# A change to a kernel

A Trainium2 kernel in raw Bass. Each change is traced through the code before it is run; then its result is given, and at the end why.

## The inputs

From the reference program:

~~~python
kernel_name = 'mk_flamingo_gated_d1_seqx_r4_c9df8a'
~~~

The reference program's inputs, by name, type and shape:

~~~text
x: float32 [16, 128, 1024]
ctx_4096: float32 [16, 128, 1024]
g_xattn: float32 [1]
g_ffn: float32 [1]
L0_xattn_Wq: float32 [1024, 1024]
L0_xattn_bq: float32 [1024]
L0_xattn_Wk: float32 [1024, 1024]
L0_xattn_bk: float32 [1024]
L0_xattn_Wv: float32 [1024, 1024]
L0_xattn_bv: float32 [1024]
L0_xattn_interference: float32 [16, 4, 4]
L0_xattn_amp: float32 [1]
L0_xattn_Wo: float32 [1024, 1024]
L0_xattn_bo: float32 [1024]
L0_ffn_W_org: float32 [1024, 1024]
L0_ffn_lora_down: float32 [8, 1024, 64]
L0_ffn_lora_up: float32 [8, 64, 1024]
L0_ffn_lora_keys: float32 [8, 128]
L0_ffn_Wq: float32 [128, 1024]
~~~

## The kernel

This version passes the check below. Parts that the changes do not touch are left out, as marked.

~~~python
from contextlib import ExitStack
import concourse.bass as bass
from concourse import mybir
F32 = mybir.dt.float32
F32R = mybir.dt.float32r
ALU = mybir.AluOpType
ACT = mybir.ActivationFunctionType
AX = mybir.AxisListType
P = 128
EPS = 1e-5
class Job:
    def __init__(self, pe, dve, act=None, reads=0, pe_wait=None, act_wait=None, dve_wait=None,
                 act_pre=None, dve_pre=None, passed=None,
                 alone=False):
        self.pe, self.dve, self.act, self.reads = pe, dve, act, reads
        self.pe_wait, self.act_wait, self.dve_wait = pe_wait, act_wait, dve_wait
        self.act_pre, self.dve_pre, self.passed, self.alone = act_pre, dve_pre, passed, alone
class Line:
    def __init__(self, banks, filled, scaled, emptied):
        self.banks, self.jobs = banks, []
        self.filled, self.scaled, self.emptied = filled, scaled, emptied
    def add(self, job):
        self.jobs.append(job)
        return len(self.jobs)
    def bank(self, n):
        return self.banks[n % len(self.banks)]
    def last_use(self, i):
        return max(n for n, job in enumerate(self.jobs) if job.pe and n % len(self.banks) == i) + 1
    def wait_filled(self, eng, end):
        eng.wait_ge(self.filled, sum(1 for job in self.jobs[:end] if job.pe))
    def run_tensor(self, pe, start=0, end=None):
        ring = len(self.banks)
        for n, job in list(enumerate(self.jobs))[start:end]:
            need = max(n + 1 - ring, job.reads, 0)
            if job.pe:
                if need:
                    pe.wait_ge(self.emptied, need)
                if job.pe_wait:
                    job.pe_wait(pe)
                job.pe(self.bank(n)).then_inc(self.filled, 1)
    def run_scalar(self, act, start=0, end=None):
        for n, job in list(enumerate(self.jobs))[start:end]:
            if job.act_pre:
                job.act_pre(act)
            if job.act:
                if job.pe:
                    self.wait_filled(act, n + 1)
                if job.act_wait:
                    job.act_wait(act)
                job.act(self.bank(n)).then_inc(self.scaled, 1)
    def run_vector(self, dve, start=0, end=None):
        scaled = sum(1 for job in self.jobs[:start] if job.act)
        for n, job in list(enumerate(self.jobs))[start:end]:
            if job.dve_pre:
                job.dve_pre(dve)
            if job.act:
                scaled += 1
                dve.wait_ge(self.scaled, scaled)
            elif job.dve and not job.alone:
                self.wait_filled(dve, n + 1)
            if job.dve_wait:
                job.dve_wait(dve)
            if job.dve:
# ... lines 64 to 70 stand in the diff
    DK = D // (NH * NM)
    HM = NH * NM
    NE, R, _ = lora_up.shape
    NK = w_key.shape[0]
    T = NB * S
    KC = D // P
    GB = 4
    NG = NB // GB
    GT = GB * S
    HALF = 512
    LC = NE * R // P
    STACK = 3 * DK
    ROWS = 2 * STACK
    ALL = ROWS + 2
    OCT = P // DK
    NOCT = HM // OCT
    PAIRS = HM // 2
    assert S == P and OCT == 8 and T % GT == 0
    x_t = x.rearrange("b s d -> (b s) d")
    out_t = out.rearrange("b s d -> (b s) d")
    k_rows = nc.dram_tensor("k_rows", (NB, NOCT, 2, STACK, 4 * P), F32, kind="Internal").ap()
    q_rows = nc.dram_tensor("q_rows", (NB, NOCT, 2, STACK, 4 * P), F32, kind="Internal").ap()
# ... lines 93 to 95 left out
    with top:
        def sem(name):
            return top.enter_context(nc.semaphore(name))
        def sb(name, shape, dt=F32, stack=top):
            return stack.enter_context(nc.sbuf_tensor(name, shape, dt))
        def arriving(name, rows, before=0):
            with ExitStack() as overlaid:
                if before:
                    sb(f"{name}_before", [P, before], stack=overlaid)
                tile = sb(name, [P, rows, D], stack=overlaid)
            return [tile[:, j, :] for j in range(rows)]
        banks = [top.enter_context(nc.psum_tensor(f"bank{i}", [P, HALF], F32)) for i in range(8)]
        ident = sb("ident", [P, P])
# ... lines 109 to 111 left out
        s_const = sem("s_const")
        s_chain = sem("s_chain")
        chain = [0]
        def link(ins):
            chain[0] += 1
            ins.then_inc(s_chain, 1)
            nc.vector.wait_ge(s_chain, chain[0])
        def split_hi(hi, bank_ap, **kw):
            return nc.scalar.activation(hi, bank_ap, ACT.Copy, **kw)
        def split_lo(lo, bank_ap, hi):
            return nc.vector.tensor_tensor(lo, bank_ap, hi.bitcast(F32), ALU.subtract)
# ... lines 123 to 135 left out
        def half_place(place, i, width):
            part = place[:, i * KC // 2:(i + 1) * KC // 2, :]
            return part.rearrange("p a (b c) -> p (a b) c", c=width)
        tin = arriving("tin", 2)
# ... lines 140 to 151 left out
        KQ, EARLY, AHEAD, LATE = 8, 4, 4, 4
        s_kq = [sem(f"s_kq{i}") for i in range(KQ)]
        def load_kq(sp, o, k_tile, q_tile, landed):
# ... lines 155 to 157 left out
            sp.dma_start(k_tile[0:ROWS].rearrange("r p t -> r (p t)").bitcast(F32), k_flat).then_inc(landed, 16)
            for a in range(2):
                rows = slice(a * STACK, (a + 1) * STACK)
                sp.dma_start(q_tile[rows, a].rearrange("r p t -> r (p t)").bitcast(F32), q_flat[rows, :]).then_inc(landed, 16)
# ... lines 162 to 170 left out
        NRAW = 3
        raw = [sb(f"raw{i}", [P, D], F32, proj) for i in range(NRAW)]
        s_raw = [sem(f"s_raw{i}") for i in range(NRAW)]
        amp_col = sb("amp_col", [P, 1], stack=proj)
        s_pairs, s_qmix = sem("s_pairs"), sem("s_qmix")
        s_qraw = [sem(f"s_qraw{i}") for i in range(KC)]
        s_tin = [sem(f"s_tin{i}") for i in range(2)]
        s_third, s_fourth = sem("s_third"), sem("s_fourth")
# ... lines 179 to 183 left out
            key_stage.append(tuple(sb(f"stage_{n}{i}", [P, GT], F32R, proj) for n in ("hi", "lo")))
# ... lines 185 to 187 left out
        flat_out = [v[:].rearrange("p q a d -> p (q a d)") for v in v_out]
# ... lines 189 to 196 left out
        with ExitStack() as st, nc.Block() as block:
            same = sb("same", [P, NM], stack=st)
            @block.sync
            def _(sp):
# ... lines 201 to 210 left out
            def _(pool):
# ... lines 212 to 216 left out
            def _(pe):
# ... lines 218 to 221 left out
            def _(dve):
# ... lines 223 to 230 left out
        class RawRing:
# ... lines 232 to 234 left out
            def take(self, src, ahead=0.5):
                slot, n = self.uses % len(self.tiles), self.uses // len(self.tiles) + 1
                free = self.last.get(slot, 0)
                def load(sp):
                    if free:
                        sp.wait_ge(self.line.emptied, free)
                    elif slot in self.guard:
                        self.guard[slot](sp)
                    dst = self.tiles[slot][0:src.shape[0], 0:src.shape[-1]]
                    sp.dma_start(dst, src).then_inc(self.sems[slot], 16)
# ... lines 245 to 248 left out
            def release(self, slot, end):
                self.last[slot] = end
        def mixed_chunk(line, ring, w, c, w_hi, w_lo, reads=0):
            slot, landed = ring.take(w[c * P:(c + 1) * P, :])
            for half in range(2):
# ... lines 254 to 259 left out
                hi, lo = (w[:, 4 * half:4 * half + 4, :] for w in (w_hi, w_lo))
# ... lines 261 to 263 left out
                end = line.add(Job(
                    pe_fn, lambda bank, hi=hi, lo=lo: split_lo(lo, bank[:].rearrange("p (q r) -> p q r", q=4), hi),
                    act=lambda bank, hi=hi: split_hi(hi, bank[:].rearrange("p (q r) -> p q r", q=4)),
                    pe_wait=ready, reads=reads))
            ring.release(slot, end)
            return end
        def split_chunk(line, ring, src, hi, lo, reads=0):
            slot, landed = ring.take(src)
            tile = ring.tiles[slot]
            def free(eng):
                if reads:
                    line.wait_filled(eng, reads)
                landed(eng)
            end = line.add(Job(None, lambda bank: split_lo(lo, tile[:], hi), act=lambda bank: split_hi(hi, tile[:]),
                               act_wait=free, dve_wait=landed))
            ring.release(slot, end)
            return end
        def transpose_jobs(line, tile, wait, hi, lo, sums=None):
            for half in range(2):
                def pe_fn(bank, half=half):
                    for q in range(4):
                        k = 4 * half + q
                        last = nc.tensor.transpose(bank[:, q * P:(q + 1) * P], tile[:, k * P:(k + 1) * P], ident[:])
                    return last
                part = slice(4 * half, 4 * half + 4)
                flat_hi = hi[:, part, :].rearrange("p a b -> p (a b)")
                flat_lo = lo[:, part, :].rearrange("p a b -> p (a b)")
                def empty(bank, part=part, flat_hi=flat_hi, flat_lo=flat_lo):
                    if sums is not None:
                        nc.vector.tensor_reduce(sums[:, part, :], bank[:].rearrange("p (q s) -> p q s", q=4),
                                                AX.X, ALU.add)
                    return split_lo(flat_lo, bank[:], flat_hi)
                end = line.add(Job(pe_fn, empty, act=lambda bank, flat_hi=flat_hi: split_hi(flat_hi, bank[:]),
                                   pe_wait=wait))
            return end
# ... lines 299 to 304 left out
        class LayerNorm:
            def __init__(self, tag, stack):
# ... lines 307 to 309 left out
                self.s_stat, self.s_root, self.s_done = (sem(f"s_ln_{n}_{tag}") for n in ("stat", "root", "done"))
            def vector_stages(self, n, tile, landed):
                def first_half(dve):
                    if n:
                        dve.wait_ge(self.s_done, n)
                    landed(dve)
                    dve.bn_stats(self.stats[:, 0, :], tile[:, 0:HALF])
                def variance(dve):
                    link(dve.bn_stats(self.stats[:, 1, :], tile[:, HALF:D]))
                    link(dve.bn_aggr(self.mv[:], self.stats[:]))
                    dve.tensor_scalar(self.mv[:, 1:2], self.mv[:, 1:2], EPS, None, ALU.add).then_inc(self.s_stat, 1)
                def inverse(dve):
                    dve.wait_ge(self.s_root, n + 1)
                    inverse_root(dve, self.mv[:, 1:2], self.root[:], self.rstd[:], self.tmp[:])
                def normalise(dve):
                    dve.tensor_scalar(tile[:], tile[:], self.mv[:, 0:1], self.rstd[:, 0:1],
                                      ALU.subtract, ALU.mult).then_inc(self.s_done, 1)
                return first_half, variance, inverse, normalise
            def vector_steps(self, n, tile, landed):
                def pre(dve):
                    for stage in self.vector_stages(n, tile, landed):
                        stage(dve)
                return pre
            def scalar_step(self, n):
                def pre(act):
                    act.wait_ge(self.s_stat, n + 1)
                    act.activation(self.root[:], self.mv[:, 1:2], ACT.Sqrt).then_inc(self.s_root, 1)
                return pre
            def done(self, n):
                return lambda eng: eng.wait_ge(self.s_done, n + 1)
        def run_phase(block, line, plan, stores_end=None, begun=0):
            @block.sync
            def _(sp):
                for _, step in sorted(plan, key=lambda e: e[0]):
# ... lines 344 to 347 left out
            def _(pe):
                line.run_tensor(pe, begun)
            @block.scalar
            def _(act):
                line.run_scalar(act, begun)
            @block.vector
            def _(dve):
                line.run_vector(dve, begun)
        def new_line(tag, banks=banks):
            return Line(banks, sem(f"s_filled_{tag}"), sem(f"s_scaled_{tag}"), sem(f"s_emptied_{tag}"))
        attend = top.enter_context(ExitStack())
        block = attend.enter_context(nc.Block())
        with proj, ExitStack() as st:
# ... lines 361 to 365 left out
            s_vraw = [sem(f"s_vraw{i}") for i in range(KC)]
            value_mixed_at = []
            norm = LayerNorm("x", st)
            query_stage = key_stage + [(t[:, 0:GT].bitcast(F32R), t[:, GT:2 * GT].bitcast(F32R)) for t in wq_own[1:]]
            s_stage = [sem(f"s_stage{i}") for i in range(2)]
            s_qstage = [sem(f"s_qstage{i}") for i in range(4)]
            s_vst = [sem(f"s_vst{i}") for i in range(2)]
            s_cleared = sem("s_cleared")
            line, plan = new_line("a"), []
            project_line = line
            def load_rest(sp):
                with nc.allow_non_contiguous_dma(reason="a few hundred small elements"):
                    for n, (tile, landed) in enumerate(((flat_out[1], s_third), (wq_own[0][:], s_fourth))):
                        sp.dma_start(tile, ctx_cols[2 + n]).then_inc(landed, 16)
                    sp.dma_start(pairs[:].rearrange("p m c a h x -> p (m c a h x)"),
                                 query_mix.partition_broadcast(P)).then_inc(s_pairs, 16)
                    sp.dma_start(graw[:, 0:1], g_xattn.partition_broadcast(P)).then_inc(s_gate, 16)
                    sp.dma_start(graw[:, 1:2], g_ffn.partition_broadcast(P)).then_inc(s_gate, 16)
            plan.append((-1.0, load_rest))
            ring = RawRing(line, plan, raw, s_raw, preloaded=NRAW)
            def x_place(g):
                return (cT_hi, cT_lo) if g % 2 == 0 else (odd_hi, odd_lo)
            def key_place(g):
                return x_place(g + 1)
            VALUE_ORDER = [*range(NB - GB, NB), *range(NB - GB)]
            CTX = NB + NB - GB
# ... lines 392 to 407 stand in the diff
                return tin[slot], lambda eng: eng.wait_ge(s_tin[slot], 16 * use)
            def ctx_jobs(n):
                tile, landed = load_input(n)
                b = n % NB
                to_hi, to_lo = key_place(b // GB) if n < NB else (cT_hi, cT_lo)
                for half in range(2):
                    cols = slice(half * HALF, (half + 1) * HALF)
                    part = slice(4 * half, 4 * half + 4)
                    hi = to_hi[:, b % GB, part, :].rearrange("p a b -> p (a b)")
                    lo = to_lo[:, b % GB, part, :].rearrange("p a b -> p (a b)")
                    def free(act, half=half):
                        if half == 0 and n >= NB:
                            line.wait_filled(act, v_end[(b - GB) % NB])
                        elif half == 0 and b >= 2 * GB:
                            line.wait_filled(act, k_end[b // GB - 2])
                        landed(act)
# ... lines 424 to 436 stand in the diff
                eng.dma_start(
                    scratch[g * GB:(g + 1) * GB, c, a, section * DK:(section + 1) * DK, :].rearrange(
                        "b d (p t) -> (d p) b t", t=P),
                    src[a * 64:(a + 1) * 64, :].rearrange("f (b t) -> f b t", t=P).bitcast(F32)
                ).then_inc(stored, 16)
            def projection_job(weight_end, input_end, second_half, hi_in, lo_in, bias, scratch, c, g, lo_section):
                queries = scratch is q_rows
                tiles, sems = (query_stage, s_qstage) if queries else (key_stage, s_stage)
                count = staged["queries" if queries else "keys"]
                staged["queries" if queries else "keys"] += 1
                slot, use = count % len(tiles), count // len(tiles)
                hi, lo = tiles[slot]
                def moving(k):
                    if second_half and k == KC // 2:
                        nc.tensor.wait_ge(line.emptied, second_half)
                    return hi_in[:, :, k, :], lo_in[:, :, k, :]
                def pe_fn(bank):
                    return three_products(
                        bank[:], lambda k: (w0_hi[:, c, k, :], w0_lo[:, c, k, :]),
                        moving, range(KC))
                def stage_free(act):
                    if use:
                        act.wait_ge(sems[slot], 96 * use)
                    elif queries and slot < 2:
                        act.wait_ge(s_stage[slot], 48 * NG * KC)
                    elif queries:
                        act.wait_ge(line.emptied, wq_end[slot - 1])
                job = Job(
                    pe_fn,
                    lambda bank: nc.vector.scalar_tensor_tensor(
                        out=lo[:], in0=bank[:], scalar=bias, in1=hi[:].bitcast(F32), op0=ALU.add, op1=ALU.subtract),
                    act=lambda bank: nc.scalar.activation(hi[:], bank[:], ACT.Identity, bias=bias),
                    reads=max(input_end, weight_end), act_wait=stage_free)
                end = line.add(job)
                def store(eng):
                    eng.wait_ge(project_line.emptied, end)
                    for section in range(3):
                        for a in range(2):
                            store_rows_of(eng, scratch, (hi, lo), sems[slot], g, c, lo_section, section, a)
                if queries and g == NG - 1 and c >= KC - LATE - 2:
                    last_stores.append(store)
                else:
                    plan.append((end + 0.6, store))
                return job
            def k_job(g, c):
                last = t_end[g * GB + GB - 1]
# ... lines 483 to 489 left out
            def v_job(b, half):
                slot, use = half, VALUE_ORDER.index(b)
                gslot = b % GB
                arrived = t_end[b if b >= NB - GB else NB + b]
                cols = slice(half * HALF, (half + 1) * HALF)
# ... lines 495 to 498 left out
                def empty(bank):
# ... lines 500 to 502 left out
                    for a in range(2):
                        last = nc.vector.tensor_tensor(out[:, :, :, a, a * DK:(a + 1) * DK],
# ... lines 505 to 507 left out
                def stage_free(dve):
                    if use:
                        dve.wait_ge(s_vst[slot], 16 * use)
                job = Job(pe_fn, empty, reads=max(arrived, wv_end[KC - 1]), dve_wait=stage_free)
                end = v_end[b] = line.add(job)
                def store(sp):
                    sp.wait_ge(line.emptied, end)
                    width = PAIRS * 32
                    sp.dma_start(v_pad[b * P:(b + 1) * P, half * width:(half + 1) * width],
                                 v_out[slot][:].rearrange("p q a d -> p (q a d)")).then_inc(s_vst[slot], 16)
# ... lines 518 to 520 left out
            def bias_columns():
                def columns(bank):
# ... lines 523 to 532 left out
                return line.add(Job(columns, take_columns, pe_wait=ready))
            def bias_rows():
                for half in range(2):
# ... lines 536 to 540 left out
                    line.add(Job(row, lambda bank, half=half: nc.vector.tensor_copy(
                        bv_row[:, half * HALF:(half + 1) * HALF], bank[:]), pe_wait=lambda pe: pe.wait_ge(s_spread, 1)))
            wk_end, wv_end, wq_end = {}, {}, {}
# ... lines 544 to 548 left out
            def value_chunk(n):
                def free(act):
                    line.wait_filled(act, k_end[NG - 2])
                    act.wait_ge(s_qmix, value_mixed_at[n])
                wv_end[n] = line.add(Job(
                    None, lambda bank: split_lo(wv_lo[:, n, :], value_raw[n], wv_hi[:, n, :]),
                    act=lambda bank: split_hi(wv_hi[:, n, :], value_raw[n]), act_wait=free))
# ... lines 556 to 569 left out
            for c in range(KC):
                job = k_job(0, c)
                if c == 0:
                    def bias_ready(act, free=job.act_wait):
                        act.wait_ge(line.emptied, columns_end)
                        free(act)
                    job.act_wait = bias_ready
# ... lines 577 to 591 left out
            def load_query(n, free, at):
                def load(sp):
                    free(sp)
                    sp.dma_start(query_tiles[n], wq_cols[n * P:(n + 1) * P, :]).then_inc(s_qraw[n], 16)
                plan.append((at, load))
            for n in range(3):
                load_query(n, lambda sp: sp.wait_ge(line.emptied, t_end[3]), len(line.jobs) + n)
            for n, slot in zip((3, 4, 5), (1, 2, 0)):
                load_query(n, lambda sp, slot=slot: sp.wait_ge(line.emptied, wk_free[slot]), len(line.jobs) + n)
            wk_free = dict(ring.last)
            load_query(6, lambda sp: line.wait_filled(sp, wk_end[KC - 1]), len(line.jobs) + 6)
            def query_chunk(n):
                def free(act):
                    line.wait_filled(act, keys_end)
                    act.wait_ge(s_qmix, mixed_at[n])
                by_chunk = query_tiles[n].rearrange("p (c j) -> p c j", j=P)
                end = wq_end[n] = line.add(Job(
                    None, lambda bank: split_lo(w0_lo[:, :, n, :], by_chunk, w0_hi[:, :, n, :]),
                    act=lambda bank: split_hi(w0_hi[:, :, n, :], by_chunk), act_wait=free))
                if n == 0:
                    load_query(KC - 1, lambda sp: sp.wait_ge(line.emptied, end), end + 0.5)
# ... lines 613 to 615 left out
            def _(pool):
                steps = 0
                def then(ins):
                    nonlocal steps
                    steps += 1
                    ins.then_inc(s_qmix, 1)
                    pool.wait_ge(s_qmix, steps)
                pool.wait_ge(s_bias, 16)
                pool.tensor_copy(spread, bcol[:, 2, :].unsqueeze(2).to_broadcast([P, KC, P])).then_inc(s_spread, 1)
                pool.wait_ge(s_pairs, 16)
                flat = pairs[:].rearrange("p m c a h x -> p (m c a h x)")
                then(pool.tensor_scalar(flat, flat, amp_col[:, 0:1], 0.1, ALU.mult, ALU.mult))
# ... lines 628 to 630 left out
                def mix_columns(tile):
                    for half in range(2):
                        cols = tile[:, half * HALF:(half + 1) * HALF]
                        old = cols.rearrange("p (c a d h x) -> p c a d h x", c=4, a=2, d=DK, h=2)
                        for m in range(4):
                            dst = mixed_part if m else mixed_sum
                            new = dst[:].rearrange("p (c a d h x) -> p c a d h x", c=4, a=2, d=DK, h=2)
                            for a in range(2):
                                last = pool.tensor_tensor(
                                    new[:, :, a, :, :, :].rearrange("p c d h x -> p c d (h x)"),
                                    old[:, :, m % 2, :, :, m // 2].unsqueeze(4).to_broadcast([P, 4, DK, 2, 2]),
                                    pairs[:, m, 4 * half:4 * half + 4, a, :, :].unsqueeze(2).to_broadcast([P, 4, DK, 2, 2]),
                                    ALU.mult)
                            then(last)
                            if m:
                                then(pool.tensor_tensor(mixed_sum[:] if m < 3 else cols, mixed_sum[:], mixed_part[:], ALU.add))
                for n in range(KC):
                    pool.wait_ge(s_vraw[n], 16)
                    mix_columns(value_raw[n])
                    value_mixed_at.append(steps)
                then(pool.tensor_scalar(flat, flat, DK ** -0.5, None, ALU.mult))
                for n in range(KC):
                    pool.wait_ge(s_qraw[n], 16)
                    mix_columns(query_tiles[n])
                    mixed_at.append(steps)
            for g in range(1, NG):
                for c in range(KC):
                    k_job(g, c)
                    if g + 1 < NG:
                        next_inputs(g, c)
                    elif c < KC // 2:
                        value_chunk(2 * c)
                        value_chunk(2 * c + 1)
                k_end[g] = len(line.jobs)
# ... lines 665 to 679 stand in the diff
                eng.wait_ge(s_stage[o % 2], 48 * NG * KC)
                eng.wait_ge(s_qstage[o % 4], 96 * (o // 4 + 1))
            products_of = []
            for g in range(NG):
                for c in range(KC if g + 1 < NG else KC - LATE):
                    job = q_job(g, c)
                    if g + 1 < NG:
# ... lines 687 to 700 stand in the diff
                                dve.memset(q_tile[:].bitcast(F32), 0.0).then_inc(s_cleared, 1)
                            for k_tile in (first_k, second_k, early_k[2], early_k[3]):
                                dve.memset(k_tile[ROWS:ALL].bitcast(F32), 1.0).then_inc(s_cleared, 1)
                        job.dve_pre = zero_queries
                    if g == NG - 1:
                        def load_early(act, o=c):
                            act.wait_ge(s_cleared, 2 * EARLY)
                            first_rows(act, o)
                            load_kq(act, o, (first_k, second_k, early_k[2], early_k[3])[o],
                                    early_q[o] if o else first_q, s_kq[o])
                        job.act_pre = load_early
            run_phase(block, line, plan)
            def projected(eng):
                eng.wait_ge(project_line.emptied, len(project_line.jobs))
                for i in range(2):
                    eng.wait_ge(s_stage[i], 48 * NG * KC)
                    eng.wait_ge(s_vst[i], 16 * NB)
                for i in range(4):
                    eng.wait_ge(s_qstage[i], 24 * NG * KC - 96)
# ... lines 720 to 729 left out
        s_keys = sem("s_keys")
        first_y = yin + [h_tiles[0], raw_d[0]]
        first_stats, first_mv = sb("first_stats", [P, GB, 2, 6]), sb("first_mv", [P, GB, 2])
        first_root, first_rstd, first_tmp = (sb(f"first_{n}", [P, GB]) for n in ("root", "rstd", "tmp"))
        s_fstat, s_froot, s_fdone = (sem(f"s_first_{n}") for n in ("stat", "root", "done"))
        def first_measure(dve, n, tile, landed):
            dve.wait_ge(landed, 16)
            dve.bn_stats(first_stats[:, n, 0, :], tile[:, 0:HALF])
            link(dve.bn_stats(first_stats[:, n, 1, :], tile[:, HALF:D]))
            link(dve.bn_aggr(first_mv[:, n, :], first_stats[:, n, :, :]))
        def first_variances(dve, lo, hi):
            dve.tensor_scalar(first_mv[:, lo:hi, 1], first_mv[:, lo:hi, 1], EPS, None, ALU.add).then_inc(s_fstat, 1)
        def first_roots(act, lo, hi, use):
            act.wait_ge(s_fstat, use)
            act.activation(first_root[:, lo:hi], first_mv[:, lo:hi, 1], ACT.Sqrt).then_inc(s_froot, 1)
        def first_invert(dve, lo, hi, use):
            dve.wait_ge(s_froot, use)
            inverse_root(dve, first_mv[:, lo:hi, 1], first_root[:, lo:hi], first_rstd[:, lo:hi], first_tmp[:, lo:hi])
        def first_normalise(dve, n, tile):
            dve.tensor_scalar(tile[:], tile[:], first_mv[:, n, 0:1], first_rstd[:, n:n + 1],
                              ALU.subtract, ALU.mult).then_inc(s_fdone, 1)
        FIRST_ORDER = (2, 0, 1, 3)
        s_raw_d = [sem(f"s_raw_d{i}") for i in range(2)]
        with ExitStack() as st:
# ... lines 754 to 761 left out
            NS = 6
            part = [sb(f"part{i}", [P, 2, 4, 4], F32, st) for i in range(NS)]
# ... lines 764 to 771 left out
                for n, tiles in (("hi", oT_hi), ("lo", oT_lo)):
# ... lines 773 to 778 left out
            s_first = [sem(f"s_first{i}") for i in range(GB)]
            s_neg = [sem(f"s_neg{i}") for i in range(KQ)]
            s_v = [[sem(f"s_v{i}_{j}") for j in range(2)] for i in range(2)]
            s_xb = [[sem(f"s_xb{i}_{j}") for j in range(2)] for i in range(2)]
            s_x2st = [[sem(f"s_x2st{i}_{j}") for j in range(2)] for i in range(2)]
            s_dn = [sem(f"s_dn{i}") for i in range(2)]
            s_zero = [sem(f"s_zero{i}") for i in range(2)]
            s_wo = [sem(f"s_wo{i}") for i in range(2)]
            s_lproj, s_lhi, s_llo, s_wohi, s_wolo = (sem(n) for n in ("s_lproj", "s_lhi", "s_llo", "s_wohi", "s_wolo"))
            (s_one, s_part, s_fold, s_max, s_nhi, s_nlo, s_two, s_exp, s_pv, s_s0, s_sum, s_o0, s_o, s_turn, s_rec, s_inv,
             s_n, s_ohi, s_olo, s_proj, s_y, s_x2, s_bo, s_bog, s_xbo, s_dhi, s_dlo) = (
                sem(n) for n in ("s_one", "s_part", "s_fold", "s_max", "s_nhi", "s_nlo", "s_two", "s_exp", "s_pv", "s_s0",
# ... lines 791 to 794 left out
            FIRST_V, O_LAG = 4 + LAG, 9
# ... lines 796 to 828 left out
            norm = LayerNorm("y", attend)
# ... lines 830 to 852 left out
            line, plan = new_line("d", one_bank + two_bank + v_bank + o_bank), []
            ring = RawRing(line, plan, arrive, s_arrive, preloaded=1)
# ... lines 855 to 865 left out
            t_end = {}
            ARRIVAL = [g * GB + i for g in range(NG) for i in ((0, 1, 2, 3) if g % 2 == 0 else (3, 0, 1, 2))]
# ... lines 868 to 870 left out
            def y_norm(n, job):
                b, slot, use = ARRIVAL[n], n % 2, (n - GB) // 2
                free = t_end[ARRIVAL[n - 2 if use else n - GB]]
                def load(sp):
                    line.wait_filled(sp, free)
                    sp.dma_start(yin[slot], x_mid[b * P:(b + 1) * P, :]).then_inc(s_yin[slot], 16)
# ... lines 877 to 879 left out
            def y_jobs(n):
                b = ARRIVAL[n]
                at = slot_of(b)
# ... lines 883 to 906 left out
            def key_jobs():
                slot, landed = ring.take(w_key)
# ... lines 909 to 920 left out
                end = line.add(Job(pe_fn, lambda bank: nc.vector.tensor_copy(key_w[:].rearrange("p k e -> p (k e)"),
                                                                             bank[:, 0:KC * NE]),
                                   pe_wait=both, dve_pre=last_sums))
                ring.release(slot, end)
                return end
            def up_chunk(k):
# ... lines 927 to 929 left out
                def landed(eng):
                    eng.wait_ge(s_up[k], 16)
                def free(act):
                    act.wait_ge(line.emptied, ring.last[3 + k])
                    landed(act)
                return line.add(Job(
# ... lines 936 to 938 left out
                    act_wait=free, dve_wait=landed))
# ... lines 940 to 972 left out
            def h_job(g, c, coef_end, stage=None):
# ... lines 974 to 982 left out
                def lo_fn(bank):
                    for i in range(GB):
                        tok = slice(i * P, (i + 1) * P)
                        last = nc.vector.scalar_tensor_tensor(
# ... lines 987 to 1001 left out
            def out_job(n, half, h_end):
                b, slot = OUT_ORDER[n], n % 2
                i, at, cols = b % GB, slot_of(b), slice(half * HALF, (half + 1) * HALF)
# ... lines 1005 to 1017 left out
                part = raw_d[slot][:, cols]
# ... lines 1019 to 1024 left out
                if half == 0:
                    def load(sp):
                        if n < 2:
                            sp.wait_ge(line.emptied, base_end)
                        else:
                            sp.wait_ge(s_ost[slot], 16 * (n // 2))
                        sp.dma_start(raw_d[slot], x_mid[b * P:(b + 1) * P, :]).then_inc(s_xres[slot], 16)
                    plan.append((base_end + 0.1 if n < 2 else out_end[n - 2] + 0.8, load))
                else:
# ... lines 1034 to 1036 left out
                    def store_half(sp, first):
                        part = slice(0, HALF) if first else cols
# ... lines 1039 to 1106 left out
            def _(sp):
# ... lines 1108 to 1175 left out
            def _(pe):
                def project(h, out, c):
                    b, k, slot = h // 2, 4 * (h % 2) + c, h % 2
                    cols = slice(out * HALF, (out + 1) * HALF)
# ... lines 1180 to 1187 left out
                    hi, lo = oT_hi[slot], oT_lo[slot]
# ... lines 1189 to 1279 left out
            def _(act):
# ... lines 1281 to 1285 left out
                def load_v(h, i):
                    b, at = h // 2, h % 2 * D + i * HALF
                    cols = slice(at, at + HALF)
                    act.dma_start(v_place[b % 2][:, cols], v_pad[b * P:(b + 1) * P, cols]).then_inc(s_v[b % 2][h % 2], 16)
                def load_xb(b, out):
                    cols = slice(out * HALF, (out + 1) * HALF)
# ... lines 1292 to 1294 left out
                def store_x2(b, out):
                    cols = slice(out * HALF, (out + 1) * HALF)
# ... lines 1297 to 1302 left out
                for s in range(SLOTS):
# ... lines 1304 to 1341 left out
                    if s in (FIRST_V + 3, FIRST_V + 5, FIRST_V + 9, FIRST_V + 12):
                        done = (FIRST_V + 3, FIRST_V + 5, FIRST_V + 9, FIRST_V + 12).index(s)
# ... lines 1344 to 1378 left out
            def _(dve):
# ... lines 1380 to 1385 left out
                for s in range(SLOTS):
                    if s < OCTS:
                        at = s % NS
# ... lines 1389 to 1423 left out
                    if s == FIRST_V + 2:
                        dve.wait_ge(s_bo, 16)
                        dve.wait_ge(s_g, 1)
                        dve.tensor_scalar(bo_row[:], bo_row[:], gates[:, 0:1], None, ALU.mult).then_inc(s_bog, 1)
# ... lines 1428 to 1450 left out
            def _(pool):
                project_line.wait_filled(pool, len(project_line.jobs))
# ... lines 1453 to 1457 left out
                def add_gated(b, out):
                    cols = slice(out * HALF, (out + 1) * HALF)
                    pool.wait_ge(s_y, 2 * b + out + 1)
                    pool.wait_ge(s_xbo, 2 * b + out + 1)
                    pool.tensor_tensor(xb[b % 2][:, cols], xb[b % 2][:, cols], gated[:], ALU.add).then_inc(s_x2, 1)
                def add_bias(b, out):
                    cols = slice(out * HALF, (out + 1) * HALF)
# ... lines 1465 to 1467 left out
                    pool.tensor_tensor(xb[b % 2][:, cols], xb[b % 2][:, cols], bo_row[:, cols], ALU.add).then_inc(s_xbo, 1)
                for s in range(SLOTS):
                    if s < OCTS:
                        at = s % NS
# ... lines 1472 to 1474 left out
                        pool.tensor_copy(neg[at][0:32], negmax[at][:]).then_inc(s_nhi, 1)
                        pool.wait_ge(s_nhi, s + 1)
                        pool.tensor_tensor(neg[at][32:64], negmax[at][:], neg[at][0:32].bitcast(F32),
                                           ALU.subtract).then_inc(s_nlo, 1)
                        pool.wait_ge(s_nlo, s + 1)
                    for half in range(2):
                        if s - half in WO_SLOTS:
                            i = WO_SLOTS.index(s - half)
                            n, cols = KC - LATE - 1 + i, slice(half * HALF, (half + 1) * HALF)
                            pool.wait_ge(s_wohi, i + 1)
                            pool.tensor_tensor(wo_lo[:, n, cols], wo_raw[WO_TILES[i]][:, cols],
                                               wo_hi[:, n, cols].bitcast(F32), ALU.subtract).then_inc(s_wolo, 1)
                    h = half_at(s, 5)
                    if h is not None:
# ... lines 1489 to 1492 left out
                        pool.tensor_tensor(o_norm[:], raw_o[:], inv[:], ALU.mult).then_inc(s_n, 1)
                    h = half_at(s, 7)
                    if h is not None:
                        pool.wait_ge(s_ohi, h + 1)
                        pool.tensor_tensor(oT_lo[h % 2][:].rearrange("p a b -> p (a b)"), o_norm[:],
                                           oT_hi[h % 2][:].rearrange("p a b -> p (a b)").bitcast(F32),
                                           ALU.subtract).then_inc(s_olo, 1)
# ... lines 1500 to 1507 left out
                    if s == FIRST_V + 4 * (HALVES - 1) + 3:
                        add_bias(NB - 1, 1)
                    n = dn_at(s - 1)
                    if n is not None:
                        pool.wait_ge(s_dhi, n + 1)
                        pool.tensor_tensor(dn_lo[:, n, :], dn_raw[n % 2][:], dn_hi[:, n, :].bitcast(F32),
                                           ALU.subtract).then_inc(s_dlo, 1)
        with attend:
            run_phase(block, line, plan, stores_end, begun=10)
def kernel(**inputs):
    import numpy as np
    import concourse.bacc as bacc
    from concourse.bass_utils import run_bass_kernel_spmd
    given = {name: np.asarray(a) for name, a in inputs.items()}
    def att(name):
        return given["L0_xattn_" + name]
    def ffn(name):
        return given["L0_ffn_" + name]
    batches, rows, d = given["x"].shape
    heads, parts, _ = att("interference").shape
# ... lines 1528 to 1533 stand in the diff
        "wq_cols": att("Wq").T.reshape(d, chunks, 2, -1, 2, 2).transpose(0, 1, 5, 3, 2, 4).reshape(d, d),
        "wk": att("Wk"),
        "wv_cols": att("Wv").T.reshape(d, chunks, 2, -1, 2, 2).transpose(0, 1, 5, 3, 2, 4).reshape(d, d),
        "biases": np.stack([att(n).reshape(chunks, P).T for n in ("bk", "bq", "bv")], 1),
        "interference": np.tile(att("interference").transpose(1, 0, 2), (P // parts, 1, 1)),
        "query_mix": att("interference").reshape(chunks, 2, 2, 2, 2, 2).transpose(2, 3, 0, 5, 1, 4).reshape(-1),
        "amp": att("amp"),
        "wo_rows": att("Wo").T.reshape(heads, -1, parts, d).transpose(0, 2, 1, 3).reshape(d, d),
        "bo": att("bo"),
        "w_org_rows": ffn("W_org").T,
        "down_rows": ffn("lora_down").transpose(1, 0, 2).reshape(d, -1),
        "lora_up": ffn("lora_up"),
        "keys_cols": ffn("lora_keys").T,
        "w_key": ffn("Wq"),
    }
    nc = bacc.Bacc("TRN2", target_bir_lowering=False, num_devices=1, dynamic_dma_scratch_size=1024)
    arrays, args = {}, []
    for name, laid_out in laid.items():
        a = np.ascontiguousarray(laid_out)
        arrays[f"in_{name}"] = a
        args.append(nc.dram_tensor(f"in_{name}", a.shape, mybir.dt.from_np(a.dtype), kind="ExternalInput").ap())
    args.append(nc.dram_tensor("out_x", given["x"].shape, F32, kind="ExternalOutput").ap())
    build(nc, *args)
    r = run_bass_kernel_spmd(nc, [arrays], core_ids=[0])
    return r.results[0]["out_x"]
~~~

## The check

Each version is built for the chip and then run in the instruction-level simulator with its race detector on. The run must end, and the outputs must be finite and agree with the reference within bounds. A version can fail by a data race, a semaphore race, a deadlock, NaN or inf, wrong values, a read of memory that it has not written, or a refusal by the build. The simulator fills memory that was never written with NaN and refuses most reads of bytes that still belong to an earlier tile.

## Change 1, to the kernel above

~~~diff
--- before.py
+++ after.py
@@ -64,7 +64,7 @@
                 job.dve(self.bank(n)).then_inc(self.emptied, 1)
             else:
                 job.passed(dve).then_inc(self.emptied, 1)
-def build(nc, x, ctx_cols, g_xattn, g_ffn, wq_cols, wk, wv_cols, biases, interference, query_mix, amp, wo_rows, bo,
+def build(nc, x, x_cols, ctx_cols, g_xattn, g_ffn, wq_cols, wk, wv_cols, biases, interference, query_mix, amp, wo_rows, bo,
           w_org_rows, down_rows, lora_up, keys_cols, w_key, out):
     NB, S, D = x.shape
     _, NH, NM = interference.shape
@@ -392,16 +392,13 @@
             t_end, v_end, k_end = {}, {}, {}
             def load_input(n):
                 slot, free = n % 2, t_end.get(n - 2, 0)
-                src = ctx_cols[n % NB] if n < CTX else x_t[(n - CTX) * P:(n - CTX + 1) * P, :]
+                src = ctx_cols[n % NB]
                 if n in (2, 3):
                     tile, third = (flat_out[1], s_third) if n == 2 else (wq_own[0][:], s_fourth)
                     return tile, lambda eng: eng.wait_ge(third, 16)
                 use = n // 2 + (n < 2)
                 def load(sp):
-                    if n - 2 < CTX:
-                        sp.wait_ge(line.emptied, free)
-                    else:
-                        line.wait_filled(sp, free)
+                    sp.wait_ge(line.emptied, free)
                     sp.dma_start(tin[slot], src).then_inc(s_tin[slot], 16)
                 if n >= 2:
                     plan.append((free - 0.5, load))
@@ -424,13 +421,89 @@
                     t_end[n] = line.add(Job(
                         None, lambda bank, lo=lo, hi=hi, cols=cols: split_lo(lo, tile[:, cols], hi),
                         act=lambda bank, hi=hi, cols=cols: split_hi(hi, tile[:, cols]), act_wait=free, dve_wait=landed))
+            ones = raw[1][:, 0:P]
+            diagonals = [raw[1][:, (1 + 2 * i) * P:(3 + 2 * i) * P] for i in range(2)]
+            norm_at, spread_end = {}, {}
+            s_xrow = [sem(f"s_xrow{i}") for i in range(2)]
+            s_xcol = [sem(f"s_xcol{i}") for i in range(4)]
+            def load_row_tile(b):
+                slot = b % 2 if b >= GB else 0
+                use = sum(1 for o in range(b + 1) if (o % 2 if o >= GB else 0) == slot)
+                if b == 0:
+                    at = t_end[CTX - 2]
+                elif b == GB + 1:
+                    at = t_end[CTX + GB - 1]
+                else:
+                    at = norm_at[b - 1 if b <= GB else b - 2]
+                def load(sp):
+                    if b in (0, GB + 1):
+                        sp.wait_ge(line.emptied, at)
+                    else:
+                        sp.wait_ge(norm.s_stat, b if b <= GB else b - 1)
+                    sp.dma_start(tin[slot], x_t[b * P:(b + 1) * P, :]).then_inc(s_xrow[slot], 16)
+                plan.append((at - 0.5, load))
+                return tin[slot], lambda eng: eng.wait_ge(s_xrow[slot], 16 * use)
+            def load_col_tile(b):
+                slot = b % 2 if b < GB else 2 + b % 2
+                use = b // 2 + 1 if b < GB else (b - GB) // 2 + 1
+                tile = (raw[2][:], tin[1], flat_out[0], flat_out[1])[slot]
+                if b in (GB, GB + 1):
+                    at = norm_at[b]
+                elif b == 0:
+                    at = wq_end[4]
+                elif b == 1:
+                    at = t_end[CTX - 1]
+                else:
+                    at = t_end[CTX + b - 2]
+                def load(sp):
+                    if b in (GB, GB + 1):
+                        sp.wait_ge(s_vst[b % 2], 16 * NB)
+                    else:
+                        sp.wait_ge(line.emptied, at)
+                    sp.dma_start(tile, x_cols[b]).then_inc(s_xcol[slot], 16)
+                plan.append((at - 0.4, load))
+                return tile, lambda eng: eng.wait_ge(s_xcol[slot], 16 * use)
             def x_norm(b, job):
-                n = CTX + b
-                job.dve_pre = norm.vector_steps(b, *load_input(n))
+                tile, landed = load_row_tile(b)
+                norm_at[b] = len(line.jobs)
+                def steps(dve):
+                    if b == 0:
+                        link(dve.memset(ones, 1.0))
+                    first_half, variance, inverse, _ = norm.vector_stages(b, tile, landed)
+                    first_half(dve)
+                    variance(dve)
+                    inverse(dve)
+                    link(dve.tensor_scalar(diagonals[b % 2][:, 0:P], ident[:], norm.mv[:, 0:1], None, ALU.mult))
+                    dve.tensor_scalar(diagonals[b % 2][:, P:2 * P], ident[:], norm.rstd[:, 0:1], None,
+                                      ALU.mult).then_inc(norm.s_done, 1)
+                job.dve_pre = steps
                 job.act_pre = norm.scalar_step(b)
-            def x_jobs(b):
-                hi, lo = x_place(b // GB)
-                t_end[CTX + b] = transpose_jobs(line, tin[b % 2], norm.done(b), hi[:, b % GB, :, :], lo[:, b % GB, :, :])
+            def x_spread(b):
+                tile, landed = load_col_tile(b)
+                columns = tile.rearrange("p (k t) -> p k t", t=P)
+                def normalise(bank):
+                    def over_chunks(part):
+                        return bank[:, part * P:(part + 1) * P].unsqueeze(1).to_broadcast([P, KC, P])
+                    link(nc.vector.tensor_tensor(columns, columns, over_chunks(0), ALU.subtract))
+                    return nc.vector.tensor_tensor(columns, columns, over_chunks(1), ALU.mult)
+                spread_end[b] = line.add(Job(
+                    lambda bank: nc.tensor.matmul(bank[:, 0:2 * P], ones, diagonals[b % 2], start=True, stop=True),
+                    normalise, pe_wait=norm.done(b), dve_wait=landed))
+                return tile
+            def x_split(b, tile):
+                to_hi, to_lo = x_place(b // GB)
+                for half in range(2):
+                    cols = slice(half * HALF, (half + 1) * HALF)
+                    part = slice(4 * half, 4 * half + 4)
+                    hi = to_hi[:, b % GB, part, :].rearrange("p a b -> p (a b)")
+                    lo = to_lo[:, b % GB, part, :].rearrange("p a b -> p (a b)")
+                    def free(act):
+                        if b < GB:
+                            line.wait_filled(act, v_end[VALUE_ORDER[NB - GB + b]])
+                        act.wait_ge(line.emptied, spread_end[b])
+                    t_end[CTX + b] = line.add(Job(
+                        None, lambda bank, lo=lo, hi=hi, cols=cols: split_lo(lo, tile[:, cols], hi),
+                        act=lambda bank, hi=hi, cols=cols: split_hi(hi, tile[:, cols]), act_wait=free))
             staged, last_stores = {"keys": 0, "queries": 0}, []
             def store_rows_of(eng, scratch, stage, stored, g, c, lo_section, section, a):
                 src = stage[1] if section == lo_section else stage[0]
@@ -665,15 +738,18 @@
             keys_end = len(line.jobs)
             for j, b in enumerate(VALUE_ORDER):
                 v_job(b, 0)
-                if j >= NB - GB:
-                    x_norm(j - NB + GB, line.jobs[-1])
                 if 6 <= j < 6 + KC:
                     query_chunk(j - 6)
+                if j >= NB - GB:
+                    tile = x_spread(j - NB + GB)
                 v_job(b, 1)
+                if NB - GB - 1 <= j < NB - 1:
+                    x_norm(j - NB + GB + 1, line.jobs[-1])
                 if j < NB - GB:
                     ctx_jobs(NB + j)
                 else:
-                    x_jobs(j - NB + GB)
+                    x_split(j - NB + GB, tile)
+            ring.release(2, t_end[CTX + GB - 2])
             def wo_chunk(c, previous):
                 split_chunk(line, ring, wo_rows[c * P:(c + 1) * P, :], rows_hi[:, c, :], rows_lo[:, c, :], reads=previous)
             def first_rows(eng, o):
@@ -687,14 +763,17 @@
                         if c in (0, 2, 4, 5):
                             x_norm((g + 1) * GB + (0, 2, 4, 5).index(c), job)
                         if c in (1, 3, 5, 6):
-                            x_jobs((g + 1) * GB + (1, 3, 5, 6).index(c))
+                            b = (g + 1) * GB + (1, 3, 5, 6).index(c)
+                            x_split(b, x_spread(b))
+                            if b == NB - 1:
+                                ring.release(1, spread_end[b])
                     else:
                         products_of.append(len(line.jobs))
                         if c:
                             wo_chunk(c - 1, products_of[c - 1])
                     if (g, c) == (NG - 1, 0):
                         def zero_queries(dve):
-                            line.wait_filled(dve, t_end[CTX + NB - 1])
+                            dve.wait_ge(line.emptied, t_end[CTX + NB - 1])
                             for i in range(2):
                                 dve.wait_ge(s_vst[i], 16 * NB)
                             for q_tile in (first_q, early_q[1], early_q[2], early_q[3]):
@@ -1528,6 +1607,7 @@
     chunks = d // P
     laid = {
         "x": given["x"],
+        "x_cols": given["x"].reshape(batches, rows, chunks, P).transpose(0, 3, 2, 1).reshape(batches, P, d),
         "ctx_cols": given["ctx_4096"].reshape(batches, rows, chunks, P).transpose(0, 3, 2, 1).reshape(batches, P, d),
         "g_xattn": given["g_xattn"],
         "g_ffn": given["g_ffn"],
~~~

### Trace

1. Hunks in order.
 - `build` gains the argument `x_cols`.
 - `load_input` keeps only context inputs (`tin`, `s_tin`).
 - A new section adds `ones` and `diagonals` in `raw[1]`; `s_xrow` (2) and `s_xcol` (4); row tiles in `tin`; column tiles in `raw[2]`, `tin[1]`, `flat_out[0]`, `flat_out[1]`; a spread job (PE, one bank) and two split jobs with no PE part.
 - The value loop is reordered and `ring.release(2, ...)` added.
 - The query loop uses spread and split, with `ring.release(1, ...)`; `zero_queries` waits on `emptied`.
 - The host adds `x_cols`.

2. Arguments and layout. `laid` has x, x_cols, ctx_cols in signature order. `transpose(0, 3, 2, 1)` gives [b, feature in chunk, chunk, token], so `"p (k t) -> p k t"` is correct and matches `ctx_cols`.

3. Sizes. NB=16 is used for the hand run (KC=8, CTX=28). `ones` is columns 0:128 of `raw[1]`, the diagonals 128:384 and 384:640, within D=1024. The matmul writes 256 fp32, 1 KiB, inside a bank. Its result is the column sum of the diagonals: mean and rstd per token on all partitions. `normalise` has one PSUM input, broadcast along chunks, on VectorE, which is legal.

4. Is `raw[1]` free when `memset(ones)` runs? Query 3 was loaded behind `wk_free[1]`, query 4 behind slot 2 and query 5 behind slot 0; the definition of `query_tiles` is left out, but these guards fit `raw[1]`, `raw[2]`, `raw[0]`. `query_chunk(3)` is at j=9 and `x_norm(0)` on `v_job(.,1)` at j=11. With chunk 3 as job i, v0(11) is i+9. Its `filled` wait implies that PE saw `emptied >= i+2`, so chunk 3 has completed on ScalarE and VectorE. The Pool mixing came before ScalarE's read through `s_qmix`. Closed.

5. Diagonal reuse. VectorE writes `diagonals[b % 2]` in norm b; PE last read it in spread b-2. In the value loop norm(b) follows spread(b-1), whose `filled` wait VectorE has passed. In the query loop c=5 attaches norm(+3) before spread(+2); norm(+3) writes diagonal 1, last read by spread(+1) at c=3. Norm(+4) at the next c=0 follows spread(+2). PE waits `s_done >= b+1`, incremented by the second diagonal write after the first is linked. The `ones` memset is linked too.

6. Statistics. Could `mv`, `rstd` or `root` be overwritten early? Norm b starts with `wait_ge(self.s_done, n)`, met only after both diagonal writes of b-1. ScalarE writes `root` after `s_stat` b+1, later than the previous inverse on VectorE. `inverse_root` is left out, though the removed `normalise` read `rstd` at the same point. The new steps read `ident` on VectorE; its writer is left out, but VectorE has waited on `filled` of many PE jobs, which come after PE's own use of constants.

7. Row tiles. b=0: `tin[0]`, waits `emptied >= t_end[26]`, the last context input of slot 0, defined at j=10 before the j=11 call. b=1..4: `tin[0]`, wait `s_stat >= b`, so row b-1 was measured; the increment comes after linked reads of both halves. b=5: `tin[1]`, waits `t_end[31]`, the split of column tile 3, which sat in `tin[1]`. b=6: `tin[0]`, `s_stat >= 5`, norms 0..4. The b=15 load waits `s_stat >= 14`, norms 0..13. Counts for slot 0 at b=0,1,2,3,4,6 are 1..6; slot 1 starts at b=5 with 1. Each load follows the measurement of the previous one in that slot, so a semaphore never has two in flight.

8. Column tiles. b=0: `raw[2]` after `wq_end[4]`; b=1: `tin[1]` after `t_end[27]`; b=2 and 3 after `t_end[28]` and `t_end[29]`, same tiles. b=4 and 5 wait `s_vst[b % 2] >= 256`, all stores from the matching `v_out`; b=6 waits `t_end[32]`, the split of b=4. The width of `flat_out` is D, since context rows are already loaded into `flat_out[1]`. Uses: slot 0 gives 1, 2; slot 2 gives 1 (b=4), 2 (b=6), up to 6 at b=14.

9. Could the sync queue block itself? Row 1 has key `norm_at[0] - 0.5` and waits for `s_stat` 1, raised in the `dve_pre` of job `norm_at[0]`; this needs row 0 (an earlier key) and only earlier jobs. Row 7 has key `norm_at[5] - 0.5` and needs norm 5, whose row 5 has key `t_end[31] - 0.5`, earlier. Column 4 has key `norm_at[4] - 0.4`; with v1(15) as job X, two splits follow, so this is X+2.6. The key of the last value store is left out; after its own job by under one, like its neighbours, it would sort earlier. Column 2 waits on split(0), whose needs (row 1, column 0, query 6) have smaller keys.

10. Compute engines. PE's spread b waits on norm b, which is the pre-step of an earlier job. ScalarE's square root waits for `s_stat` from the same job's VectorE pre-step, which needs only earlier ScalarE jobs. The split's ScalarE part waits `emptied >= spread_end[b]`, an earlier VectorE job. No cycle.

11. Read after write on the column tile. The subtract is linked before the multiply. The multiply increments `emptied`; ScalarE waits for it; VectorE's low split waits for `scaled`. Closed on both readers.

12. Overwriting inputs still being multiplied. `x_split(0)` writes cT slot 0, read by `VALUE_ORDER[12] = 8`, 8 % 4 = 0; `free` waits for its second half to be filled. For b>=4 the other place was read by queries of group g-1; completion of spread b implies those earlier PE jobs, since the Trainium skill's TensorE page states that matmuls complete in program order.

13. Does any `wait_filled` become too weak now that `t_end` of x counts no PE job? `load_input` no longer meets x, and `zero_queries` moved to `emptied`, which covers ScalarE and VectorE reads of `flat_out`. `q_job` is partly left out; `Job.reads` waits on `emptied`.

14. Ring. After eight key chunks the next slots are 2, 0, 1. Slot 2 is released at `t_end[30]`, the split of b=2, its last column use. Slot 1 is released at `spread_end[15]`, the last read of `ones`, before the first output-weight `take` in the last group.

15. Late binding. `steps` and the row `load` look up `norm` when called, and `norm` is rebound later to the "y" object. Is it the right one? `mixed_at` is filled inside the Pool body and indexed by ScalarE closures, and closures over `line` run before `line` is rebound, so bodies run when decorated. `run_phase` comes before the rebinding. The change adds six more semaphores.

16. Forecast. No fault follows from the printed lines. The riskiest new access is the reuse of `raw[1]` for `ones` and `diagonals`, closed by PE's `need = max(n + 1 - ring, ...)` wait behind v0(11) and by `ring.release(1, spread_end[b])`. Remaining doubt lies in the left-out store key and tile definitions. The version is expected to pass.

Verdict before the run: it passes the check (chance of passing: 83 in 100).

### Result

The version passed the check. It also gave the right result on a Trainium2 chip.

## Why change 1 passed

A near version failed with a data race:

~~~text
RaceCondition: Single-core race (core 0)
WRITE(early_k2) without proper synchronization with prior op READ(v_out1) which is DVE instruction #474, but this WRITE is only synchronized with DVE instructions through #473.
Prior Instruction I-5360 : DVE TensorTensor wait:S[s_scaled_a]>=174 out=[dt.float32r@place_b_set+7168:[[8192, 128], [1, 512]]] in=[dt.float32@v_out1_set:[[1024, 128], [1, 512]], dt.float32@place_b_set+3072:[[8192, 128], [1, 512]]] op=AluOpType.subtract  update:S[s_emptied_a]++1
Current Instruction I-5373 : DVE Memset out=[dt.float32@early_k2_set+49152:[[512, 2], [1, 512]]] mode=Const constant=1065353216  update:S[s_cleared]++1
~~~

From that version to this one:

~~~diff
--- before.py
+++ after.py
@@ -774,4 +774,5 @@
                     if (g, c) == (NG - 1, 0):
                         def zero_queries(dve):
+                            dve.wait_ge(line.emptied, t_end[CTX + NB - 1])
                             for i in range(2):
                                 dve.wait_ge(s_vst[i], 16 * NB)
~~~

The easiest place to break is the clearing of tiles that overlay `flat_out[1]`, which now holds column tiles. With 16 batches (implied by the printed counts), the last column tile, b=15, sits there, and the `split_lo` jobs in `x_split` read it on VectorE. At (NG - 1, 0), `zero_queries` then writes `memset` into `early_k[2]` and other tiles.

The line that keeps it right is `dve.wait_ge(line.emptied, t_end[CTX + NB - 1])`. It covers both split jobs of b=15, since each VectorE subtract raises `emptied` on completion.

The near version lacked it and waited only on `s_vst`, which counts value stores. The message pairs the subtract I-5360, VectorE #474, reading `v_out1`, with the memset I-5373 on `early_k2`, ordered only through #473. Its operands (`v_out1` from column 0, `place_b` at 3072 = 3 * 1024) fit the first half of b=15, likely that job.

The deciding rule comes from the message: program order on VectorE does not order a later write behind an earlier read without a wait or an explicit drain. In the kernel before the change x was transposed from `tin`, so the printed readers of `flat_out` were the context splits and the value stores; the `s_vst` waits in `zero_queries` covered the stores.

The trace in hindsight. The forecast was right. Step 13 decided it: it says `zero_queries` moved to `emptied`, "which covers ScalarE and VectorE reads of flat_out". The closing step ranked `raw[1]` as riskiest; the near run shows the sharp place was `flat_out[1]`.

Step 7 is false where it says the increment "comes after linked reads of both halves". `first_half` issues its `bn_stats` without `link`; only the second `bn_stats` and `bn_aggr` are linked, and they follow the first on the same engine.

Step 12 is inexact for b=4 to 7. They are split while g is 0, so there are no queries of group g-1. The jobs that last read that place are the value jobs, which read it as `wv_hi`. They too are earlier PE jobs, so the step's conclusion holds.

Steps 4, 8, 9 and 14 leaned on left-out lines: the query tile places, the width of `flat_out`, the value store key and how many chunks the ring took. The pass settles those doubts for this build; the chip run gave the right result too.

To carry over. When a change makes a compute engine read a buffer whose last reader was a DMA before, check that every later overwrite of the memory beneath it, even by that same engine, is ordered behind the new reader's completion and not only behind the store semaphore.
